# A change to a kernel

A Trainium2 kernel in raw Bass. Each change is traced through the code before it is run; then its result is given, and at the end why.

## The inputs

From the reference program:

~~~python
kernel_name = 'mk_seq_preln_d1_jaxref_r8_251525'
_drawn_inputs = setup_inputs
def setup_inputs(seed: int=0):
    np.random.seed(seed)
    _w = jnp.asarray
    def _L0_attn_setup():
        import jax, jax.numpy as jnp
        import numpy as np
        B, S, IN_DIM, D_MODEL, NUM_HEADS = (4, 256, 128, 128, 16)
        HEAD_DIM = D_MODEL // NUM_HEADS
        CAUSAL = True
        NEG = -9000000000000000.0
        def _xavier(key, shape):
            fan_out, fan_in = shape
            limit = (6.0 / (fan_in + fan_out)) ** 0.5
            return jax.random.uniform(key, shape, jnp.float32, -limit, limit)
        key = jax.random.key(seed)
        ks = jax.random.split(key, 5)
        x = jax.random.normal(ks[0], (B, S, IN_DIM), jnp.float32)
        Wq = _xavier(ks[1], (D_MODEL, IN_DIM))
        Wk = _xavier(ks[2], (D_MODEL, IN_DIM))
        Wv = _xavier(ks[3], (D_MODEL, IN_DIM))
        Wo = _xavier(ks[4], (D_MODEL, D_MODEL))
        bq = jnp.zeros((D_MODEL,), jnp.float32)
        bk = jnp.zeros((D_MODEL,), jnp.float32)
        bv = jnp.zeros((D_MODEL,), jnp.float32)
        bo = jnp.zeros((D_MODEL,), jnp.float32)
        return {'x': x, 'Wq': Wq, 'bq': bq, 'Wk': Wk, 'bk': bk, 'Wv': Wv, 'bv': bv, 'Wo': Wo, 'bo': bo}
    _L0_attn_in = _L0_attn_setup()
    def _L0_ffn_setup():
        import jax, jax.numpy as jnp
        import numpy as np
        B, S, H, I, E = (2, 512, 128, 64, 8)
        key = jax.random.key(seed)
        ks = jax.random.split(key, 5)
        scale_h = 1.0 / np.sqrt(H)
        scale_i = 1.0 / np.sqrt(I)
        return {'hidden_states': jax.random.normal(ks[0], (B, S, H), dtype=jnp.float32), 'gate_w': jax.random.normal(ks[1], (E, H), dtype=jnp.float32) * scale_h, 'w_gate': jax.random.normal(ks[2], (E, I, H), dtype=jnp.float32) * scale_h, 'w_up': jax.random.normal(ks[3], (E, I, H), dtype=jnp.float32) * scale_h, 'w_down': jax.random.normal(ks[4], (E, H, I), dtype=jnp.float32) * scale_i}
    _L0_ffn_in = _L0_ffn_setup()
    _d = {'L0_attn_x': _L0_attn_in['x'], 'L0_attn_Wq': _L0_attn_in['Wq'], 'L0_attn_bq': _L0_attn_in['bq'], 'L0_attn_Wk': _L0_attn_in['Wk'], 'L0_attn_bk': _L0_attn_in['bk'], 'L0_attn_Wv': _L0_attn_in['Wv'], 'L0_attn_bv': _L0_attn_in['bv'], 'L0_attn_Wo': _L0_attn_in['Wo'], 'L0_attn_bo': _L0_attn_in['bo'], 'L0_ffn_gate_w': _L0_ffn_in['gate_w'], 'L0_ffn_w_gate': _L0_ffn_in['w_gate'], 'L0_ffn_w_up': _L0_ffn_in['w_up'], 'L0_ffn_w_down': _L0_ffn_in['w_down']}
    _x0 = _d['L0_attn_x']
    _d['L0_attn_x'] = jax.random.normal(jax.random.fold_in(jax.random.key(seed), 1), (4, 1024, 128), dtype=_x0.dtype)
    del _x0
    return _d
def setup_inputs(seed=0):
    import zlib
    import numpy as np
    out = dict(_drawn_inputs(seed))
    spreads = {'L0_attn_bq': (0.0, 0.1),
     'L0_attn_bk': (0.0, 0.1),
     'L0_attn_bv': (0.0, 0.1),
     'L0_attn_bo': (0.0, 0.1)}
    factors = {}
    for name, (base, spread) in spreads.items():
        noise = np.random.default_rng([zlib.crc32(name.encode()), seed]).standard_normal(out[name].shape)
        drawn = base * np.exp(spread * noise) if base else spread * noise
        out[name] = jnp.asarray(drawn.astype(out[name].dtype))
    for name, factor in factors.items():
        out[name] = (out[name] * factor).astype(out[name].dtype)
    return out
~~~

## The kernel

This version passes the check below. Parts that the changes do not touch are left out, as marked.

~~~python
import concourse.bass as bass
from concourse import mybir
from contextlib import ExitStack
FP32 = mybir.dt.float32
BF16 = mybir.dt.bfloat16
ALU = mybir.AluOpType
ACT = mybir.ActivationFunctionType
AX = mybir.AxisListType
P = 128
BATCH, SEQ, DIM = 4, 1024, 128
HEADS, HD = 16, 8
EXPERTS, INNER = 8, 64
PAIRS = EXPERTS // 2
HALF = 512
TPH = HALF // P
TILES = BATCH * SEQ // P
STEPS = BATCH * SEQ // HALF
# ... lines 18 to 25 left out
SCALE = float(HD) ** -0.5
MASKED = -1e30
LOWEST = -3e38
SLOTS = [(c, j, max(0, P * j - HALF * c), HALF - max(0, P * j - HALF * c))
# ... lines 30 to 32 left out
LOADS = [(i, rg, s, 1) for i, sl in enumerate(SLOTS) if sl[3] > HALF // 2 for s in range(2) for rg in range(2)]
LOADS += [(i, rg, 0, 2) for i, sl in enumerate(SLOTS) if sl[3] <= HALF // 2 for rg in range(2)]
# ... lines 35 to 42 left out
PIECES += [(HALF, 0, [(3, s, 0, True)]) for s in range(2)]
NC0 = len(PIECES)
PIECES.append((2 * P, 0, [(5, s, HALF, True) for s in range(2)]))
PIECES.append((2 * P, 1, [(6, s, HALF, False) for s in range(2)]))
PIECES += [(HALF, 0, [(7, s, HALF, True)]) for s in range(2)]
PIECES += [(HALF, 2, [(qt, s, 0, False)]) for qt in range(4, 8) for s in range(2)]
# ... lines 49 to 54 left out
    seen = {"S": 0, "V": 0, "P": 0}
    for letter in ORDER:
        n = seen.get(letter, 0)
        seen[letter] = n + 1
# ... lines 59 to 75 left out
for half, after in zip(HALVES, HALVES[1:]):
# ... lines 77 to 95 left out
def slot_loaded(u, i):
    return load_at(u, SLOT_LOADS[i][-1]) + 1
def diag_at(u, i):
    return u * len(DIAG) + DIAG.index(i) + 1
def layer_kernel(nc, x, wq_t, wk_t, wv_t, wo_t, bq, bk, bv, bo, gate_t, wg_t, wu_t, wd_t, out):
    split = nc.dram_tensor("split_parts", (2, 3, UNITS, HD, GH * SEQ), BF16, kind="Internal").ap()
    inverse = nc.dram_tensor("inverse_sums", (UNITS * GH, SEQ), FP32, kind="Internal").ap()
    sums = nc.dram_tensor("value_sums", (UNITS, GH, HD + 1, SEQ), FP32, kind="Internal").ap()
    x_tiles = x.rearrange("b (n p) f -> p (b n) f", p=P)
    out_tiles = out.rearrange("b (n p) f -> p (b n) f", p=P)
    ctx = ExitStack()
    with ctx:
        def sb(name, shape, dt=FP32):
            return ctx.enter_context(nc.sbuf_tensor(name, shape, dt))
        def sem(name):
            return ctx.enter_context(nc.semaphore(name))
        w_qkv = sb("w_qkv", [P, 3, DIM])
        w_o = sb("w_o", [P, DIM])
        w_gate = sb("w_gate", [P, EXPERTS])
        w_g = sb("w_g", [P, EXPERTS * INNER])
        w_u = sb("w_u", [P, EXPERTS * INNER])
        w_d = sb("w_d", [P, PAIRS, DIM])
        b_qk = sb("b_qk", [P, 2])
        b_v = sb("b_v", [P, 1])
        b_o = sb("b_o", [P, DIM])
        ident = sb("ident", [P, P])
# ... lines 122 to 128 stand in the diff
        v_all = sb("v_all", [P, BATCH, SEQ // P, UPB * GH, HD + 1])
        stats = sb("stats", [P, 2, TPH, 6])
        moments = sb("moments", [P, 2, TPH, 2])
        spread = sb("spread", [P, 2, TPH])
        rstd = sb("rstd", [P, 2, TPH])
        moments1 = sb("moments1", [P, STEPS, TPH, 2])
        spread1 = sb("spread1", [P, STEPS, TPH])
        rstd1 = sb("rstd1", [P, STEPS, TPH])
        xn = sb("xn", [P, 2, TPH, DIM])
        xn_t = sb("xn_t", [P, 2, HALF])
        qk = sb("qk", [P, 3, 2, 2, HALF])
        rest = sb("rest", [P, 2, 2, HALF])
        part = sb("part", [P, 2, 2, 3, HALF], BF16)
        q_rows = sb("q_rows", [P, 3, 2, SEQ], BF16)
        k_rows = sb("k_rows", [P, 3, 2, SEQ], BF16)
        prob = sb("prob", [P, NB, GH, HALF])
        top_p = sb("top_p", [P, 3, SEQ // P, GH])
        top = sb("top", [P, 2, TPH, GH])
        top_rest = sb("top_rest", [P, 2, TPH, GH])
        top_part = sb("top_part", [P, 2, TPH, 2, 3, 2], BF16)
        top_rows = sb("top_rows", [12, 2, HALF], BF16)
        sum_sb = sb("sum_sb", [P, 2, HALF])
        numer, denom = qk[:, 0, 0, :, :], qk[:, 0, 1, :, :]
        attn = rest[:, 0, :, :]
# ... lines 153 to 161 stand in the diff
        hidden, silu = prob[:, 0, :, :], prob[:, 1, 0:2, :]
        y = sb("y", [P, 2, TPH, DIM])
# ... lines 164 to 169 stand in the diff
            return [sem(name + "_0"), sem(name + "_1")]
        weights_in = sem("weights_in")
        bias_in = sem("bias_in")
        bv_wide_set = sem("bv_wide_set")
        bias_mm = sem("bias_mm")
        bias_set = sem("bias_set")
        qkv_in = sem("qkv_in")
        x_in = [sem(f"x_in_{n}") for n in range(STEPS)]
        k_rows_set = sem("k_rows_set")
        const_set = sem("const_set")
        v_ones_set = sem("v_ones_set")
        top_low_set = sem("top_low_set")
        moments_set = sem("moments_set")
        rstd_set = sem("rstd_set")
        xn_set = pair_of("xn_set")
        turned = pair_of("turned")
        xn_t_set = pair_of("xn_t_set")
        q_mm = pair_of("q_mm")
        k_mm = pair_of("k_mm")
        v_mm = pair_of("v_mm")
        qk_set = pair_of("qk_set")
        part2_set = sem("part2_set")
        part3_set = pair_of("part3_set")
        v_set = pair_of("v_set")
        split_out = pair_of("split_out")
        dve_chain = sem("dve_chain")
        pool_chain = sem("pool_chain")
        rows_in = [sem(f"rows_in_{k}") for k in range(3)]
        top_in = [[sem(f"top_in_{k}_{c}") for c in range(2)] for k in range(3)]
        load_mm = sem("load_mm")
        exp_done = sem("exp_done")
        diag_done = sem("diag_done")
        values_mm = sem("values_mm")
        sum_set = sem("sum_set")
        sum_out = pair_of("sum_out")
        use_mm = sem("use_mm")
        use_free = sem("use_free")
        top_set = sem("top_set")
        top_part_set = sem("top_part_set")
        bo_added = sem("bo_added")
        attn_in = pair_of("attn_in")
        sums_in = sem("sums_in")
        inv_set = sem("inv_set")
        inv_out = sem("inv_out")
        attn_set = sem("attn_set")
        proj_mm = sem("proj_mm")
        moments3 = sem("moments3")
        rstd3 = sem("rstd3")
        xn3 = sem("xn3")
        xn_turned = sem("xn_turned")
# ... lines 220 to 235 stand in the diff
        y_out = pair_of("y_out")
        def hold(eng, s, value):
            if value > 0:
                eng.wait_ge(s, value)
        class Chain:
            def __init__(self, eng, s):
                self.eng, self.s, self.n = eng, s, 0
            def link(self, ins):
                self.n += 1
                ins.then_inc(self.s, 1)
                self.eng.wait_ge(self.s, self.n)
        def load_half(eng, u, rg):
            k = u % 3
            heads = slice(2 * rg * SEQ, (2 * rg + 2) * SEQ)
            for first_row, n in PART_ROWS:
                q_part = {3: 0, 2: 1, 1: 2}[n]
                rows = slice(64 * rg + first_row * HD, 64 * rg + (first_row + n) * HD)
                eng.dma_start(q_rows[rows, k, :, :].rearrange("p s t -> p (s t)"),
                              split[0, q_part, u, :, None, heads].to_broadcast((HD, n, 2 * SEQ))
                              ).then_inc(rows_in[k], 16)
                eng.dma_start(k_rows[rows, k, :, :].rearrange("p s t -> p (s t)"),
                              split[1, 0:n, u, :, heads].rearrange("n d t -> d n t")).then_inc(rows_in[k], 16)
        FRONT = (4, 7, 8)
        block = ctx.enter_context(nc.Block())
        @block.sync
        def _(sp):
# ... lines 262 to 269 left out
            for dst, src in ((b_v[:], bv), (w_o[:], wo_t), (b_o[:], bo.to_broadcast((P, DIM)))):
# ... lines 271 to 273 left out
            def send_parts(b, h, units=range(UPB)):
                sp.wait_ge(part3_set[h], b + 1)
                rows = UPB * b + units.start, UPB * b + units.stop
                sp.dma_start(split[:, :, rows[0]:rows[1], :, :]
                             .rearrange("s n u d (g t) -> (u d g) (s n) t", g=GH)
                             [:, :, h * HALF:(h + 1) * HALF],
# ... lines 280 to 284 left out
            def send_top(u, c):
                k = u % 3
                sp.wait_ge(use_free, USE["turn", u, c] + 1)
                for rg in range(2):
                    sp.dma_start(q_rows[64 * rg + ROWS:64 * rg + ROWS_M, k, :, c * HALF:(c + 1) * HALF],
                                 top_rows[6 * rg:6 * rg + 6, c, :]).then_inc(top_in[k][c], 16)
            def send_sums(u, c):
                sp.wait_ge(sum_set, 2 * u + c + 1)
                for g in range(GH):
                    sp.dma_start(sums[u, g, :, c * HALF:(c + 1) * HALF],
# ... lines 295 to 307 left out
            for dst, src in ((w_gate[:], gate_t), (w_g[:], wg_t), (w_u[:], wu_t),
                             (w_d[:], wd_t.rearrange("(q r) f -> r q f", q=PAIRS))):
                sp.dma_start(dst, src).then_inc(weights_in, 16)
            def step(u, between=None):
# ... lines 312 to 320 left out
                if u + 2 < UNITS:
                    hold(sp, load_mm, load_at(u, 0))
# ... lines 323 to 335 left out
            def load_attn(b, h):
                tokens = slice(h * HALF, (h + 1) * HALF)
                sp.dma_start(numer[:, h, :], sums[b * UPB:(b + 1) * UPB, :, 0:HD, tokens]
                             .rearrange("u g d t -> (u g) d t")).then_inc(attn_in[h], 16)
                sp.dma_start(denom[:, h, :], inverse[b * HEADS:(b + 1) * HEADS, None, tokens]
                             .to_broadcast((HEADS, HD, HALF))).then_inc(attn_in[h], 16)
# ... lines 342 to 382 left out
        def _(pool):
            chain = Chain(pool, pool_chain)
            g = nc.gpsimd
            chain.link(g.memset(ident[:], 0.0))
            chain.link(g.affine_select(out=ident[:], in_=ident[:], pattern=[[-1, P]], base=0,
                                       channel_multiplier=1, compare_op=ALU.not_equal, fill=1.0))
            g.tensor_copy(ident_b[:], ident[:]).then_inc(const_set, 1)
            g.memset(minus_half[:], -0.5).then_inc(const_set, 1)
            def rsqrt(h, dst_sem):
                chain.link(g.tensor_scalar(spread[:, h, :], moments[:, h, :, 1], EPS, None, ALU.add))
                g.tensor_tensor(rstd[:, h, :], spread[:, h, :], minus_half[:, 0:TPH], ALU.pow).then_inc(dst_sem, 1)
            def rsqrt1(n, steps):
                pool.wait_ge(moments_set, n + steps)
                dst = spread1[:, n:n + steps, :].rearrange("p n i -> p (n i)")
                chain.link(g.tensor_scalar(dst, moments1[:, n:n + steps, :, 1].rearrange("p n i -> p (n i)"),
                                           EPS, None, ALU.add))
                g.tensor_tensor(rstd1[:, n:n + steps, :].rearrange("p n i -> p (n i)"), dst,
                                minus_half[:, 0:steps * TPH], ALU.pow).then_inc(rstd_set, 1)
            pool.wait_ge(const_set, 2)
            rsqrt1(0, 1)
            rsqrt1(1, 1)
            chain.link(g.memset(pick[:], 0.0))
            chain.link(g.memset(shade[:], 0.0))
            for rg in range(2):
                rows = slice(64 * rg, 64 * rg + 64)
                for e in range(2):
                    chain.link(g.affine_select(out=pick[rows, e, :], in_=pick[rows, e, :], pattern=[[-1, P]],
                                               base=64 * e, channel_multiplier=1, compare_op=ALU.not_equal,
                                               fill=1.0))
                    chain.link(g.affine_select(out=shade[rows, e, :], in_=shade[rows, e, :], pattern=[[-1, P]],
                                               base=64 * e, channel_multiplier=1, compare_op=ALU.is_ge,
                                               fill=MASKED))
            rsqrt1(2, 2)
            g.memset(v_all[:, :, :, :, HD:HD + 1], 1.0).then_inc(v_ones_set, 1)
            pool.wait_ge(part2_set, 1)
            g.tensor_tensor(part[:, 0, :, 2, :], rest[:, 0, :, :], part[:, 0, :, 1, :],
# ... lines 419 to 430 stand in the diff
                pool.wait_ge(rstd_set, b + 2)
                for h in range(2):
                    pool.wait_ge(turned[h], b)
                    for i in range(TPH):
                        n = 2 * b + h
                        last = g.tensor_scalar(xn[:, h, i, :], x_sb[:, n * TPH + i, :], moments1[:, n, i, 0:1],
                                               rstd1[:, n, i:i + 1], ALU.subtract, ALU.mult)
                    last.then_inc(xn_set[h], 1)
            def take_rest(b, h):
                pool.wait_ge(qk_set[h], 2 * b + 2)
                pool.wait_ge(split_out[h], 16 * (b + 1))
                chain.link(g.tensor_copy(part[:, h, :, 0, :], qk[:, b % 3, h, :, :]))
                chain.link(g.tensor_tensor(rest[:, h, :, :], qk[:, b % 3, h, :, :], part[:, h, :, 0, :], ALU.subtract))
            def take_parts(b, h):
                chain.link(g.tensor_copy(part[:, h, :, 1, :], rest[:, h, :, :]))
                g.tensor_tensor(part[:, h, :, 2, :], rest[:, h, :, :], part[:, h, :, 1, :],
                                ALU.subtract).then_inc(part3_set[h], 1)
            scale(2)
            scale(3)
            def split_top(u, c):
                pool.wait_ge(top_set, 2 * u + c + 1)
                if u:
                    pool.wait_ge(use_mm, USE["turn", u - 1, c] + 1)
                src = top[:, c].rearrange("p i (r s) -> p i r s", r=2)
                rest_of = top_rest[:, c].rearrange("p i (r s) -> p i r s", r=2)
                parts = top_part[:, c]
                chain.link(g.tensor_copy(parts[:, :, :, 0, :], src))
                chain.link(g.tensor_tensor(rest_of, src, parts[:, :, :, 0, :], ALU.subtract))
                chain.link(g.tensor_copy(parts[:, :, :, 1, :], rest_of))
# ... lines 460 to 462 left out
            def add_bo(i):
                for j in range(TPH):
                    last = g.tensor_tensor(x_sb[:, i * TPH + j, :], x_sb[:, i * TPH + j, :], b_o[:], ALU.add)
# ... lines 466 to 487 left out
            def step(u, between=None):
                for i in range(len(SLOTS)):
                    if between:
                        between(i)
                    if i in DIAG:
                        pool.wait_ge(exp_done, slot_loaded(u, i))
                        blockv = prob[:, i % NB, :, 0:P]
                        g.affine_select(out=blockv, in_=blockv, pattern=[[0, GH], [1, P]], base=0,
                                        channel_multiplier=-1, compare_op=ALU.is_ge,
                                        fill=0.0).then_inc(diag_done, 1)
# ... lines 498 to 503 left out
            def weigh(b, h):
                pool.wait_ge(attn_in[h], b * 32 + 32)
                g.tensor_tensor(attn[:, h, :], numer[:, h, :], denom[:, h, :], ALU.mult).then_inc(attn_set, 1)
# ... lines 507 to 523 left out
        def _(act):
            a = nc.scalar
            act.wait_ge(const_set, 2)
            rows = k_rows[:].rearrange("p k s t -> p (k s t)")
            a.activation(rows, minus_half[:, 0:1].to_broadcast((P, 3 * 2 * SEQ)), ACT.Copy, scale=2.0
# ... lines 529 to 533 left out
            def copy_xn(b, h):
                bank = made(("xn_t", b, h), turned)
                hold(act, v_mm[h], b)
                a.activation(xn_t[:, h, :], ps[:, bank, :], ACT.Copy).then_inc(xn_t_set[h], 1)
            def copy_side(b, h, side):
# ... lines 539 to 541 left out
                a.activation(qk[:, b % 3, h, side, :], ps[:, bank, :], ACT.Identity,
                             bias=b_qk[:, side:side + 1]).then_inc(qk_set[h], 1)
            def copy_v(b, h):
                bank = made(("v", b, h), v_mm)
                a.activation(v_all[:, b, h * TPH:(h + 1) * TPH, :, 0:HD],
                             ps[:, bank, :].rearrange("p (j g d) -> p j g d", j=TPH, d=HD),
                             ACT.Copy).then_inc(v_set[h], 1)
# ... lines 549 to 567 left out
            load_half(act, 0, 1)
            for e in EARLY[3:]:
                take(e)
            def take_sums(u, c):
                act.wait_ge(values_mm, slot_at(u, LAST[c]) + 1)
                hold(act, sum_out[c], 64 * u)
                a.activation(sum_sb[:, c, :], ps[:, BANK_V, :], ACT.Copy).then_inc(sum_set, 1)
            def step(u, between=None):
                for n, (i, rg, s, heads) in enumerate(LOADS):
                    cols = SLOTS[i][3]
                    act.wait_ge(load_mm, load_at(u, n) + 1)
                    if n == SLOT_LOADS[i][0]:
                        hold(act, values_mm, slot_at(u, i) - NB + 1)
                    g0 = 2 * rg + s
                    a.activation(prob[:, i % NB, g0:g0 + heads, 0:cols],
                                 ps[:, load_at(u, n) % 3, 0:heads * cols].rearrange("p (s t) -> p s t", s=heads),
                                 ACT.Exp, scale=SCALE).then_inc(exp_done, 1)
                    if n == SLOT_LOADS[i][-1]:
                        if i == 1 and u:
                            take_sums(u - 1, 1)
                        if i == LAST[0] + 2:
                            take_sums(u, 0)
                        if between:
                            between(i)
            for u in range(UNITS - 1):
                step(u)
# ... lines 594 to 606 stand in the diff
            def lead_in(i):
# ... lines 608 to 621 stand in the diff
                more = n < STEPS
                back(n4, 0)
                if more:
# ... lines 625 to 635 stand in the diff
            chain = Chain(dve, dve_chain)
            v = nc.vector
            def count_moments(src, h, done):
                for i in range(TPH):
                    last = v.bn_stats(stats[:, h, i, :], src(i))
                chain.link(last)
                for i in range(TPH):
                    last = v.bn_aggr(moments[:, h, i, :], stats[:, h, i, :])
                last.then_inc(done, 1)
            def normalise(src, h, done):
                for i in range(TPH):
                    last = v.tensor_scalar(xn[:, h, i, :], src(i), moments[:, h, i, 0:1], rstd[:, h, i:i + 1],
                                           ALU.subtract, ALU.mult)
                last.then_inc(done, 1)
            def x_of(b, h):
                return lambda i: x_sb[:, b * (2 * TPH) + h * TPH + i, :]
            def measure(n):
                dve.wait_ge(x_in[n], 16)
                for i in range(TPH):
                    last = v.bn_stats(stats[:, n % 2, i, :], x_sb[:, n * TPH + i, :])
                chain.link(last)
                for i in range(TPH):
                    last = v.bn_aggr(moments1[:, n, i, :], stats[:, n % 2, i, :])
                last.then_inc(moments_set, 1)
            def scale(b, h):
                hold(dve, turned[h], b)
                dve.wait_ge(rstd_set, h + 1 if b == 0 else 3)
                for i in range(TPH):
                    n = 2 * b + h
                    last = v.tensor_scalar(xn[:, h, i, :], x_sb[:, n * TPH + i, :], moments1[:, n, i, 0:1],
                                           rstd1[:, n, i:i + 1], ALU.subtract, ALU.mult)
                last.then_inc(xn_set[h], 1)
            def take_parts(h):
                dve.wait_ge(qk_set[h], 2)
                chain.link(v.tensor_copy(part[:, h, :, 0, :], qk[:, 0, h, :, :]))
                chain.link(v.tensor_tensor(rest[:, h, :, :], qk[:, 0, h, :, :], part[:, h, :, 0, :],
# ... lines 672 to 675 left out
                else:
                    chain.link(second)
# ... lines 678 to 682 left out
            scale(0, 0)
            scale(0, 1)
# ... lines 685 to 687 left out
            v.tensor_copy(xs[:, 0, 0, :], b_v[:].to_broadcast((P, DIM))).then_inc(bv_wide_set, 1)
            take_parts(0)
            scale(1, 0)
            take_parts(1)
            scale(1, 1)
            dve.wait_ge(bias_mm, 1)
            v.tensor_tensor(b_o[:], b_o[:], ps[:, 4, 0:DIM], ALU.add).then_inc(bias_set, 1)
# ... lines 695 to 697 left out
            def piece(n, r):
                width, place, blocks = PIECES[n]
                banks = ps[:, pair_banks(r), :]
                if width == P:
                    qts = slice(blocks[0][0], blocks[2][0] + 1, blocks[2][0] - blocks[0][0])
                    return v.tensor_reduce(
                        top_p[:, place, qts, :].rearrange("p x (r s) -> p r x s", r=2),
                        banks.rearrange("p r (x s t) -> p r x s t", x=2, s=2), AX.X, ALU.max)
                qt, s = blocks[0][0], blocks[0][1]
                if width == 2 * P:
                    return v.tensor_reduce(top_p[:, place, qt, :],
                                           banks.rearrange("p r (s t) -> p (r s) t", s=2), AX.X, ALU.max)
                return v.tensor_reduce(top_p[:, place, qt, s:s + 3:2], banks, AX.X, ALU.max)
            def turn(c, r):
                src = ps[0:12, pair_banks(r).start, :].bitcast(BF16)[:, 0:HALF]
                return v.tensor_copy(top_rows[:, c, :], src)
            def join(u, c):
                if u:
                    dve.wait_ge(top_part_set, 2 * (u - 1) + c + 1)
                v.tensor_reduce(top[:, c].rearrange("p i g -> p (i g)"),
                                top_p[:, 0:2 + c, c * TPH:(c + 1) * TPH, :].rearrange("p r i g -> p (i g) r"),
                                AX.X, ALU.max).then_inc(top_set, 1)
            def take(e):
                kind, u, n = e
                r = USE[e]
                if kind == "turn" and u:
                    dve.wait_ge(top_in[(u - 1) % 3][n], 32 * ((u - 1) // 3 + 1))
                if kind == "piece" and n in (0, NC0) and u:
                    dve.wait_ge(top_set, 2 * (u - 1) + 2)
                dve.wait_ge(use_mm, r + 1)
                ins = piece(n, r) if kind == "piece" else turn(n, r)
                ins.then_inc(use_free, 1)
                if kind == "piece" and n in (NC0 - 1, NP - 1):
                    dve.wait_ge(use_free, USE[e] + 1)
                    join(u, 0 if n == NC0 - 1 else 1)
            def invert(b0, b1):
                v.reciprocal(inv[:, b0:b1], inv[:, b0:b1]).then_inc(inv_set, 1)
            for e in LEAD:
                if e[0] in ("piece", "turn"):
                    take(e)
            for u in range(UNITS):
                if u == UNITS - 1:
                    dve.wait_ge(const_set, 4)
                    dve.wait_ge(sums_in, 16 * (BATCH - 1))
                    invert(0, BATCH - 1)
# ... lines 743 to 748 stand in the diff
                dve.wait_ge(bo_added, n)
                dve.wait_ge(proj_mm, n)
                chain.link(v.tensor_tensor(x1_of(b, h), ps[:, BANK_PROJ, :].rearrange("p (n f) -> p n f", n=TPH),
                                           x1_of(b, h), ALU.add))
                count_moments(x_of(b, h), h, moments3)
                dve.wait_ge(rstd3, n)
                normalise(x_of(b, h), h, xn3)
            def route(n, h):
                dve.wait_ge(logit_mm, n)
                logits = ps[:, BANK_ROUTE, 0:TPH * EXPERTS].rearrange("p (n e) -> p n e", n=TPH)
                v.tensor_reduce(best[:, h, :], logits, AX.X, ALU.max).then_inc(best_set, 1)
                dve.wait_ge(best_set, n)
# ... lines 761 to 778 stand in the diff
                dve.wait_ge(down_mm, n)
                hold(dve, y_out[h], b * 16)
                v.tensor_tensor(y[:, h, :, :], ps[:, BANK_DOWN, :].rearrange("p (n f) -> p n f", n=TPH),
                                x1_of(b, h), ALU.add).then_inc(y_set, 1)
# ... lines 783 to 800 stand in the diff
        @block.tensor
        def _(pe):
            mm = nc.tensor.matmul
            pe.wait_ge(const_set, 2)
            def turn_tiles(src, bank):
                for i in range(TPH):
                    last = nc.tensor.transpose(ps[:, bank, i * P:(i + 1) * P], src[:, i, :], ident[:])
                return last
            def turn1(b, h, bank):
                pe.wait_ge(xn_set[h], b + 1)
                return turn_tiles(xn[:, h], bank)
            def project(b, h, side, bank):
                pe.wait_ge(xn_t_set[h], b + 1)
                return mm(ps[:, bank, :], w_qkv[:, side, :], xn_t[:, h, :], start=True, stop=True)
            def project_v(b, h, bank):
                pe.wait_ge(xn_t_set[h], b + 1)
                for i in range(TPH):
                    last = mm(ps[:, bank, i * P:(i + 1) * P], xn_t[:, h, i * P:(i + 1) * P],
                              w_qkv[:, 2, :], start=True, stop=True)
                return last
            for n in range(64):
                mm(ps[:, 3, 0:P], ident_b[:], ident_b[:], start=True, stop=True)
            turn1(0, 0, 0).then_inc(turned[0], 1)
            turn1(0, 1, 4).then_inc(turned[1], 1)
            pe.wait_ge(qkv_in, 16 * 5)
# ... lines 826 to 846 left out
            mm(ps[:, 4, 0:DIM], xs[:, 0, 0, :], w_o[:], start=True, stop=True).then_inc(bias_mm, 1)
# ... lines 848 to 854 left out
            def piece(u, n, r):
# ... lines 856 to 859 left out
                for m, (qt, s, k0, _) in enumerate(blocks):
                    for rg in range(2):
                        rows = slice(64 * rg, 64 * rg + ROWS)
                        last = mm(ps[:, first_bank + rg, m * width:(m + 1) * width],
# ... lines 864 to 866 left out
                if masked[0]:
                    for e in range(2):
                        for rg in range(2):
                            rows = slice(64 * rg, 64 * rg + 64)
                            dst = (ps[:, first_bank + rg, :].rearrange("p (m t) -> p m t", t=width)
                                   [:, :, width - P + 64 * e:width])
                            last = mm(dst, pick[rows, e, :],
                                      shade[rows, e, None, 64 * e:P].to_broadcast((64, len(blocks), P - 64 * e)),
                                      start=False, stop=True, skip_group_check=True)
                return last
            def turn(c, r):
                bank_b = ps[0:12, pair_banks(r).start, :].bitcast(BF16)
                for i in range(TPH):
                    last = nc.tensor.transpose(bank_b[:, i * P:(i + 1) * P],
                                               top_part[:, c, i].rearrange("p r n s -> p (r n s)"), ident_b[:])
                return last
            def use(e):
# ... lines 884 to 889 left out
                hold(pe, use_free, r - 1)
                ins = piece(u, n, r) if kind == "piece" else turn(n, r)
                ins.then_inc(use_mm, 1)
            def load(u, n):
                i, rg, s, heads = LOADS[n]
                c, j, q0, cols = SLOTS[i]
# ... lines 896 to 899 left out
                hold(pe, exp_done, l - 2)
                rows = slice(64 * rg, 64 * rg + ROWS_M)
                for m in range(heads):
                    last = mm(ps[:, l % 3, m * cols:(m + 1) * cols],
                              k_rows[rows, k, s + m, j * P:(j + 1) * P],
                              q_rows[rows, k, s + m, c * HALF + q0:(c + 1) * HALF],
                              start=True, stop=True)
                last.then_inc(load_mm, 1)
            def values(u, i):
                c, j, q0, n = SLOTS[i]
                b, first_head = u // UPB, (u % UPB) * GH
                if j == 0:
                    hold(pe, sum_set, 2 * u + c)
# ... lines 913 to 915 left out
                    pe.wait_ge(exp_done, slot_loaded(u, i))
                for g in range(GH):
                    last = mm(ps[32 * g:32 * g + HD + 1, BANK_V, q0:HALF], v_all[:, b, j, first_head + g, :],
                              prob[:, i % NB, g, 0:n], start=(j == 0), stop=(i == LAST[c]))
                last.then_inc(values_mm, 1)
            for e in LEAD:
                if e[0] in ("piece", "turn"):
                    use(e)
                else:
                    early(*e)
            pe.wait_ge(xn_t_set[1], BATCH)
            pe.wait_ge(qk_set[1], 2 * BATCH)
            pe.wait_ge(v_set[1], BATCH)
            def project3(n, h):
                pe.wait_ge(attn_set, n)
                for i in range(TPH):
                    last = mm(ps[:, BANK_PROJ, i * P:(i + 1) * P], attn[:, h, i * P:(i + 1) * P], w_o[:],
                              start=True, stop=True)
                last.then_inc(proj_mm, 1)
            def turn_xn(n, h):
                pe.wait_ge(xn3, n)
                turn_tiles(xn[:, h], BANK_TURN).then_inc(xn_turned, 1)
            def logits(n, h):
                pe.wait_ge(xn_t3, n)
                for i in range(TPH):
# ... lines 941 to 966 stand in the diff
                hold(pe, y_set, n - 1)
                for i in range(TPH):
                    for pr in range(PAIRS):
                        last = mm(ps[:, BANK_DOWN, i * P:(i + 1) * P], hidden[:, pr, i * P:(i + 1) * P],
                                  w_d[:, pr, :], start=(pr == 0), stop=(pr == PAIRS - 1))
                last.then_inc(down_mm, 1)
            def lead_in(i):
                if i == FRONT[0]:
                    pe.wait_ge(const_set, 4)
                    pe.wait_ge(use_free, len(USES))
                    pe.wait_ge(weights_in, 16 * 4)
                    project3(1, 0)
                if i == FRONT[1]:
                    turn_xn(1, 0)
                if i == FRONT[2]:
                    logits(1, 0)
                    project3(2, 1)
            for u in range(UNITS):
                for e in ORDERS[u]:
                    if e[0] == "load":
                        load(u, e[2])
                    elif e[0] == "values":
                        values(e[1], e[2])
                        if e[1] == UNITS - 1:
# ... lines 991 to 1015 stand in the diff
           L0_attn_bo, L0_ffn_gate_w, L0_ffn_w_gate, L0_ffn_w_up, L0_ffn_w_down):
    import numpy as np
    import concourse.bacc as bacc
    from concourse.bass_utils import run_bass_kernel_spmd
    def t(w):
        return np.ascontiguousarray(np.asarray(w).T)
    def by_unit(w):
        return np.ascontiguousarray(w.reshape(-1, HEADS // GH, GH, HD).transpose(0, 1, 3, 2)).reshape(-1, DIM)
    rows = EXPERTS * INNER
    given = {
        "x": np.asarray(L0_attn_x),
        "wq_t": by_unit(t(L0_attn_Wq)), "wk_t": by_unit(t(L0_attn_Wk)), "wv_t": t(L0_attn_Wv), "wo_t": t(L0_attn_Wo),
        "bq": by_unit(np.asarray(L0_attn_bq)).reshape(DIM, 1), "bk": by_unit(np.asarray(L0_attn_bk)).reshape(DIM, 1),
        "bv": np.asarray(L0_attn_bv).reshape(DIM, 1), "bo": np.asarray(L0_attn_bo).reshape(1, DIM),
        "gate_t": t(L0_ffn_gate_w),
        "wg_t": t(np.asarray(L0_ffn_w_gate).reshape(rows, DIM)),
        "wu_t": t(np.asarray(L0_ffn_w_up).reshape(rows, DIM)),
        "wd_t": np.ascontiguousarray(np.asarray(L0_ffn_w_down).transpose(0, 2, 1)).reshape(rows, DIM),
    }
    nc = bacc.Bacc("TRN2", target_bir_lowering=False, num_devices=1)
    args = [nc.dram_tensor(n, a.shape, FP32, kind="ExternalInput").ap() for n, a in given.items()]
    out = nc.dram_tensor("out", (BATCH, SEQ, DIM), FP32, kind="ExternalOutput").ap()
    layer_kernel(nc, *args, out)
    r = run_bass_kernel_spmd(nc, [given], core_ids=[0])
    return r.results[0]["out"]
~~~

## The check

Each version is built for the chip and then run in the instruction-level simulator with its race detector on. The run must end, and the outputs must be finite and agree with the reference within bounds. A version can fail by a data race, a semaphore race, a deadlock, NaN or inf, wrong values, a read of memory that it has not written, or a refusal by the build. The simulator fills memory that was never written with NaN and refuses most reads of bytes that still belong to an earlier tile. The race detector takes semaphore waits and drains, with what follows from them, as order. Queue order serves between TensorE's matmuls and transposes, except in the row-tile case below; on another engine it does not order a compute instruction's write after an earlier compute instruction's read, whatever the distance. It also counts as data races, when nothing orders them, two engines on one PSUM bank and 32-partition quadrant, reads included; two matmuls from different row tiles of one tiling mode into one bank and quadrant; and two Pool instructions in which different Q7 cores both read or both write the same 16 partitions, the cores being counted from each operand's start partition. A wait on an engine's compute instruction covers its earlier compute instructions. Most reads of SBUF or PSUM bytes last written under another tensor's name are refused, padding included.

## Change 1, to the kernel above

~~~diff
--- before.py
+++ after.py
@@ -122,7 +122,7 @@
         ident_b = sb("ident_b", [P, P], BF16)
         pick = sb("pick", [P, 2, P], BF16)
         shade = sb("shade", [P, 2, P], BF16)
-        shut = sb("shut", [EXPERTS, EXPERTS * INNER], BF16)
+        rank_of = sb("rank_of", [P, PAIRS])
         ramp = sb("ramp", [P, TPH, EXPERTS])
         minus_half = sb("minus_half", [P, 2 * TPH])
         x_sb = sb("x_sb", [P, TILES, DIM])
@@ -153,9 +153,8 @@
         inv = sb("inv", [P, BATCH, INV_COLS])
         best = sb("best", [P, 2, TPH])
         hit = sb("hit", [P, 2, TPH, EXPERTS])
-        first = sb("first", [P, 2, TPH])
-        refused = sb("refused", [P, 2, TPH, EXPERTS], BF16)
-        refused_t = sb("refused_t", [EXPERTS, HALF], BF16)
+        rank = sb("rank", [P, 2, TPH], BF16)
+        rank_b = sb("rank_b", [P, 2, HALF])
         weight = sb("weight", [P, 2, TPH])
         xs = sb("xs", [P, 2, TPH, DIM])
         xs_t = sb("xs_t", [P, 2, HALF])
@@ -164,6 +163,7 @@
         ps = ctx.enter_context(nc.psum_tensor("ps", [P, 8, HALF], FP32))
         BANK_V = 3
         BANK_PROJ, BANK_TURN, BANK_ROUTE, BANK_GATE, BANK_UP, BANK_DOWN = 5, 6, 7, (0, 1), (2, 4), 3
+        BANK_RANK = BANK_GATE[0]
         def pair_banks(r):
             return slice(4 + 2 * (r % 2), 6 + 2 * (r % 2))
         def pair_of(name):
@@ -220,16 +220,18 @@
         xn_t3 = sem("xn_t3")
         logit_mm = sem("logit_mm")
         best_set = sem("best_set")
-        tanh_set = sem("tanh_set")
-        refused_set = sem("refused_set")
-        refused_turned = sem("refused_turned")
-        refused_t_set = sem("refused_t_set")
+        act_chain = sem("act_chain")
+        rank_of_set = sem("rank_of_set")
+        rank_set = sem("rank_set")
+        rank_mm = sem("rank_mm")
+        rank_b_set = sem("rank_b_set")
         xs_set = sem("xs_set")
         xs_turned = sem("xs_turned")
         xs_t_set = sem("xs_t_set")
         gate_mm = sem("gate_mm")
         up_mm = sem("up_mm")
         silu_set = sem("silu_set")
+        chosen_set = sem("chosen_set")
         hidden_set = sem("hidden_set")
         down_mm = sem("down_mm")
         y_set = sem("y_set")
@@ -419,12 +421,7 @@
                             ALU.subtract).then_inc(part3_set[0], 1)
             for e in range(EXPERTS):
                 last = g.memset(ramp[:, :, e:e + 1], float(EXPERTS - e))
-            last.then_inc(const_set, 1)
-            chain.link(g.memset(shut[:], MASKED))
-            chain.link(g.affine_select(out=shut[:], in_=shut[:], pattern=[[1, EXPERTS * INNER]], base=0,
-                                       channel_multiplier=-INNER, compare_op=ALU.is_ge, fill=0.0))
-            g.affine_select(out=shut[:], in_=shut[:], pattern=[[-1, EXPERTS * INNER]], base=INNER - 1,
-                            channel_multiplier=INNER, compare_op=ALU.is_ge, fill=0.0).then_inc(const_set, 1)
+            last.then_inc(const_set, 2)
             rsqrt1(4, 2)
             rsqrt1(6, 2)
             def scale(b):
@@ -594,13 +591,19 @@
             def copy_xn3(n, h):
                 act.wait_ge(xn_turned, n)
                 a.activation(xn_t[:, h, :], ps[:, BANK_TURN, :], ACT.Copy).then_inc(xn_t3, 1)
-            def tanh(n, h):
+            def weigh_rows(n, h):
                 act.wait_ge(best_set, n)
-                a.activation(weight[:, h, :], best[:, h, :], ACT.Tanh, scale=0.5).then_inc(tanh_set, 1)
-            def copy_refused(n):
-                act.wait_ge(refused_turned, n)
-                a.activation(refused_t[:], ps[0:EXPERTS, BANK_ROUTE, :].bitcast(BF16)[:, HALF:],
-                             ACT.Copy).then_inc(refused_t_set, 1)
+                a.activation(weight[:, h, :], best[:, h, :], ACT.Tanh, scale=0.5).then_inc(act_chain, 1)
+                act.wait_ge(act_chain, 2 * n - 1)
+                a.activation(weight[:, h, :], weight[:, h, :], ACT.Copy, scale=0.5, bias=0.5).then_inc(act_chain, 1)
+                act.wait_ge(act_chain, 2 * n)
+                for i in range(TPH):
+                    last = a.activation(xs[:, h, i, :], xn[:, h, i, :], ACT.Copy, scale=weight[:, h, i:i + 1])
+                last.then_inc(xs_set, 1)
+            def copy_rank(n, h):
+                act.wait_ge(rank_mm, n)
+                hold(act, hidden_set, 4 * (n - 2))
+                a.activation(rank_b[:, h, :], ps[:, BANK_RANK, :], ACT.Copy).then_inc(rank_b_set, 1)
             def copy_xs(n, h):
                 act.wait_ge(xs_turned, n)
                 a.activation(xs_t[:, h, :], ps[:, BANK_TURN, :], ACT.Copy).then_inc(xs_t_set, 1)
@@ -608,14 +611,14 @@
                 if i == FRONT[1] + 1:
                     copy_xn3(1, 0)
                 if i == FRONT[2] + 1:
-                    tanh(1, 0)
+                    weigh_rows(1, 0)
             step(UNITS - 1, lead_in)
             take_sums(UNITS - 1, 1)
             def back(n4, pr):
                 act.wait_ge(gate_mm, n4 + pr + 1)
                 hold(act, hidden_set, n4 + pr - 1)
                 a.activation(silu[:, pr % 2, :], ps[:, BANK_GATE[pr % 2], :], ACT.Silu).then_inc(silu_set, 1)
-            copy_refused(1)
+            copy_rank(1, 0)
             copy_xs(1, 0)
             for n in range(1, STEPS + 1):
                 n4, h = 4 * (n - 1), (n - 1) % 2
@@ -625,11 +628,11 @@
                     copy_xn3(n + 1, 1 - h)
                 back(n4, 1)
                 if more:
-                    tanh(n + 1, 1 - h)
+                    weigh_rows(n + 1, 1 - h)
                 back(n4, 2)
                 back(n4, 3)
                 if more:
-                    copy_refused(n + 1)
+                    copy_rank(n + 1, 1 - h)
                     copy_xs(n + 1, 1 - h)
         @block.vector
         def _(dve):
@@ -743,6 +746,9 @@
                 for e in ORDERS[u]:
                     if e[0] in ("piece", "turn"):
                         take(e)
+            for e in range(EXPERTS):
+                last = v.memset(rank_of[INNER * (e % 2):INNER * (e % 2 + 1), e // 2:e // 2 + 1], float(EXPERTS - e))
+            last.then_inc(rank_of_set, 1)
             def x1_of(b, h):
                 return x_sb[:, b * (2 * TPH) + h * TPH:b * (2 * TPH) + (h + 1) * TPH, :]
             def residual(n, b, h):
@@ -761,18 +767,16 @@
                 chain.link(v.tensor_tensor(hit[:, h], logits,
                                            best[:, h, :, None].to_broadcast((P, TPH, EXPERTS)), ALU.is_equal))
                 chain.link(v.tensor_tensor(hit[:, h], hit[:, h], ramp[:], ALU.mult))
-                chain.link(v.tensor_reduce(first[:, h, :], hit[:, h], AX.X, ALU.max))
-                v.tensor_tensor(refused[:, h], hit[:, h],
-                                first[:, h, :, None].to_broadcast((P, TPH, EXPERTS)),
-                                ALU.not_equal).then_inc(refused_set, 1)
-                dve.wait_ge(tanh_set, n)
-                chain.link(v.tensor_scalar(weight[:, h, :], weight[:, h, :], 0.5, 0.5, ALU.mult, ALU.add))
-                for i in range(TPH):
-                    last = v.tensor_scalar(xs[:, h, i, :], xn[:, h, i, :], weight[:, h, i:i + 1], None, ALU.mult)
-                last.then_inc(xs_set, 1)
+                v.tensor_reduce(rank[:, h, :], hit[:, h], AX.X, ALU.max).then_inc(rank_set, 1)
+            def choose(n, h, pr):
+                n_pr = 4 * (n - 1) + pr + 1
+                dve.wait_ge(rank_b_set, n)
+                dve.wait_ge(silu_set, n_pr)
+                v.scalar_tensor_tensor(silu[:, pr % 2, :], rank_b[:, h, :], rank_of[:, pr:pr + 1],
+                                       silu[:, pr % 2, :], ALU.is_equal, ALU.mult).then_inc(chosen_set, 1)
             def back(n4, pr):
                 dve.wait_ge(up_mm, n4 + pr + 1)
-                dve.wait_ge(silu_set, n4 + pr + 1)
+                dve.wait_ge(chosen_set, n4 + pr + 1)
                 v.tensor_tensor(hidden[:, pr, :], ps[:, BANK_UP[pr % 2], :], silu[:, pr % 2, :],
                                 ALU.mult).then_inc(hidden_set, 1)
             def finish(n, b, h):
@@ -783,18 +787,22 @@
             residual(1, 0, 0)
             route(1, 0)
             residual(2, 0, 1)
+            dve.wait_ge(rank_of_set, 1)
             for n in range(1, STEPS + 1):
                 b, h = divmod(n - 1, 2)
                 n4 = 4 * (n - 1)
                 if n == 3:
                     dve.wait_ge(sums_in, 16 * BATCH)
                     invert(BATCH - 1, BATCH)
+                choose(n, h, 0)
                 back(n4, 0)
+                choose(n, h, 1)
                 back(n4, 1)
                 if n < STEPS:
                     route(n + 1, 1 - h)
-                back(n4, 2)
-                back(n4, 3)
+                for pr in (2, 3):
+                    choose(n, h, pr)
+                    back(n4, pr)
                 if n + 2 <= STEPS:
                     residual(n + 2, b + 1, h)
                 finish(n, b, h)
@@ -941,26 +949,26 @@
                     last = mm(ps[:, BANK_ROUTE, i * EXPERTS:(i + 1) * EXPERTS], xn_t[:, h, i * P:(i + 1) * P],
                               w_gate[:], start=True, stop=True)
                 last.then_inc(logit_mm, 1)
-            def turn_refused(n, h):
-                pe.wait_ge(refused_set, n)
-                turned_rows = ps[0:EXPERTS, BANK_ROUTE, :].bitcast(BF16)[:, HALF:]
-                for i in range(TPH):
-                    last = nc.tensor.transpose(turned_rows[:, i * P:(i + 1) * P], refused[:, h, i, :], ident_b[:])
-                last.then_inc(refused_turned, 1)
+            def spread_rank(n, h):
+                pe.wait_ge(rank_set, n)
+                hold(pe, silu_set, 4 * (n - 1) - 1)
+                for i in range(TPH):
+                    last = mm(ps[:, BANK_RANK, i * P:(i + 1) * P], rank[:, h, i:i + 1].to_broadcast((P, P)),
+                              ident_b[:], start=True, stop=True)
+                last.then_inc(rank_mm, 1)
             def turn_xs(n, h):
                 pe.wait_ge(xs_set, n)
                 turn_tiles(xs[:, h], BANK_TURN).then_inc(xs_turned, 1)
-            def back(n, n4, h, pr):
+            def gate(n, n4, h, pr):
                 if pr == 0:
+                    pe.wait_ge(rank_b_set, n)
                     pe.wait_ge(xs_t_set, n)
-                    pe.wait_ge(refused_t_set, n)
-                cols = slice(pr * P, (pr + 1) * P)
                 hold(pe, silu_set, n4 + pr - 1)
-                gate = ps[:, BANK_GATE[pr % 2], :]
-                mm(gate, w_g[:, cols], xs_t[:, h, :], start=True, stop=False)
-                mm(gate, shut[:, cols], refused_t[:], start=False, stop=True).then_inc(gate_mm, 1)
+                mm(ps[:, BANK_GATE[pr % 2], :], w_g[:, pr * P:(pr + 1) * P], xs_t[:, h, :], start=True, stop=True
+                   ).then_inc(gate_mm, 1)
+            def up(n4, h, pr):
                 hold(pe, hidden_set, n4 + pr - 1)
-                mm(ps[:, BANK_UP[pr % 2], :], w_u[:, cols], xs_t[:, h, :], start=True, stop=True
+                mm(ps[:, BANK_UP[pr % 2], :], w_u[:, pr * P:(pr + 1) * P], xs_t[:, h, :], start=True, stop=True
                    ).then_inc(up_mm, 1)
             def down(n, n4):
                 pe.wait_ge(hidden_set, n4 + PAIRS)
@@ -991,25 +999,29 @@
                             lead_in(e[2])
                     else:
                         use(e)
-            turn_refused(1, 0)
-            turn_xs(1, 0)
             pe.wait_ge(exp_done, load_at(UNITS, 0))
             pe.wait_ge(sum_set, 2 * UNITS)
+            spread_rank(1, 0)
+            turn_xs(1, 0)
             for n in range(1, STEPS + 1):
                 n4, h = 4 * (n - 1), (n - 1) % 2
                 more = n < STEPS
-                back(n, n4, h, 0)
+                gate(n, n4, h, 0)
+                gate(n, n4, h, 1)
                 if more:
                     turn_xn(n + 1, 1 - h)
-                back(n, n4, h, 1)
+                up(n4, h, 0)
+                gate(n, n4, h, 2)
                 if more:
                     logits(n + 1, 1 - h)
-                back(n, n4, h, 2)
-                back(n, n4, h, 3)
+                up(n4, h, 1)
+                gate(n, n4, h, 3)
+                up(n4, h, 2)
+                up(n4, h, 3)
                 if n + 2 <= STEPS:
                     project3(n + 2, h)
                 if more:
-                    turn_refused(n + 1, 1 - h)
+                    spread_rank(n + 1, 1 - h)
                     turn_xs(n + 1, 1 - h)
                 down(n, n4)
 def kernel(L0_attn_x, L0_attn_Wq, L0_attn_bq, L0_attn_Wk, L0_attn_bk, L0_attn_Wv, L0_attn_bv, L0_attn_Wo,
~~~

### Trace

1. The hunks, in order.
 - `shut` goes; `rank_of` [128,4] fp32 comes.
 - `first`, `refused` and `refused_t` go; `rank` (bf16) and `rank_b` (fp32, [P,2,512]) come.
 - `BANK_RANK` is bank 0.
 - Four semaphores go and six come.
 - Pool loses the `shut` fill, and the `ramp` memset adds 2 to `const_set`.
 - ACT gains `weigh_rows` (weight and `xs`) and `copy_rank`.
 - DVE gains the `rank_of` memsets and `choose`, which edits `silu` in place.
 - PE gains `spread_rank`, loses the `shut` matmul, and splits `back` into `gate` and `up` in a new order.

2. Constants. `const_set` had 2 + 1 + 1 = 4; now it has 2 + 2 = 4. Visible waits are for 2 and 4. The 4 now rests on the last `ramp` memset, which covers the seven before it, and `shut` has no reader left. The Trainium skill's quick reference says that compute semaphores increment by 1, yet nothing printed shows an increment of 2 being refused. The removed links protected `shut` only; the `pick` and `shade` links remain. Left-out waits on `const_set` cannot be judged.

3. Values. `hit*ramp` reduced by max gives 8-e for the first hit, exact in bf16. Max adds nothing up, and these values are exact in bf16, so a bf16 output loses nothing here. `spread_rank` computes lhsT.T @ ident with lhsT[k,m] = rank[k], so out[m,n] = rank[n] on all 128 partitions. Both operands are bf16 and the output is 128 fp32 columns in bank 0. The four `start=True` matmuls use disjoint columns and none accumulates, so clearing bits harms nothing. `rank_of` at partition q, column pr holds 8-(2pr+q//64), and `w_g` column pr*128+q belongs to that same expert. Equality yields 1 only for the chosen expert; the others give 0*silu, with finite silu. `down` then sums all pairs as before.

4. Operands. The memsets start at partitions 0 and 64. `scalar_tensor_tensor` has `rank_b`, `silu` and the [P,1] scalar in SBUF, all at partition 0, so its inputs share a quadrant. ACT Copy takes immediate scale and bias, or a per-partition scale; the ScalarE page allows immediates or [128,1] pointers. Pool touches no PSUM.

5. `act_chain`: for n=1, tanh gives 1 and waits for 1, Copy gives 2 and waits for 2. For n=8 it is 15 and 16. Each wait names ACT's own latest increment. Is `weight[:,h]` of n-2 still being read when tanh n writes? The readers carry `xs_set`, PE `turn_xs(n-2)` waits for that, and ACT `copy_xs(n-2)` waited for `xs_turned`. Closed, and the same wait frees `xs[:,h]`.

6. `xs[:,0,0]` once held the wide `b_v`, written by DVE and read by PE's bias matmul. DVE waits for `bias_mm` 1, and ACT's first `xs` write follows `best_set` 1, a later DVE instruction. Ordered.

7. `xn` has a new reader, ACT. Can `normalise` in `residual(n+2)` overwrite `xn[:,h]` early? DVE runs it after `choose(n,...)`, which waited for `rank_b_set` n. `copy_rank(n)` stands behind `weigh_rows(n)` on ACT, and a wait covers earlier ACT work. For n=1, `residual(2)` touches slot 1 and `residual(3)` follows `choose(1)`. ACT's read of fresh `xn` is covered because `best_set` n is later on DVE than `normalise`.

8. `hit` and `rank` reuse: `route(n+2)` runs in trip n+1, after `rank_b_set` n, which follows `rank_mm` n and hence `rank_set` n. The earlier read of `hit` and PE's read of `rank` are both finished. `best` was read by tanh before `copy_rank(n)`, so it is covered too.

9. `rank_b[:,h]`: `copy_rank(n)` holds `hidden_set` 4(n-2). For n=3 that is 4, reached after `back` pair 3 of trip 1, which waited for chosen 4. All four `choose` reads are done.

10. Bank 0. For n=1 the moved `exp_done` wait now precedes `spread_rank`, so no exp reads it. For n=2 the hold is silu 3, the last bank 0 gate (pair 2) of trip 1. `gate(n,...,0)` waits for `rank_b_set` n, so ACT has finished its copy. Pair 1 uses bank 1 with silu n4; pairs 2 and 3 hold n4+1 and n4+2. Up banks 2 and 4 hold hidden n4-1, n4, n4+1, n4+2, each matching the reader two pairs earlier.

11. Banks 6 and 7. `turn_xs(n)` follows `xs_set` n, behind `copy_xn3(n)` on ACT. `turn_xn(n+1)` follows `gate` pair 0, which waited for `xs_t_set` n. `logits(n+1)` follows the `rank_set` n wait, so DVE has read bank 7. The old `xs_t[:,h]` readers, `gate(n-2)` and `up(n-2)`, precede `rank_mm` n on PE, which ACT waits for before `copy_xs(n)`.

12. `silu` in place: ACT sets silu k, `choose` waits k, chosen k, DVE `back` waits k, hidden k. ACT's rewrite of the same half at k+2 holds hidden k. Two reads and one write are enclosed. `hidden` is rewritten only after `finish` waited for `down_mm`.

13. Can trip n lock? PE: gate0, gate1, turn_xn (xn3 n+1 came in an earlier trip), up0, gate2 needs silu n4+1. ACT back0 needs only gate0, then copies xn, feeding logits. up1 needs hidden n4, already there. DVE back1 and `route(n+1)` run, giving `best_set`, so `weigh_rows` proceeds, then ACT back2 with hidden n4+1. gate3, up2, up3 follow. `project3(n+2)` precedes `spread_rank(n+1)`, whose `rank_set` and silu 4n-1 come from work already supplied. `copy_rank(n+1)` holds hidden 4(n-1), passed. `down` gets hidden n4+4. Trip 8 skips the `more` parts on all three engines. At the start, ACT needs `best_set` 1 at slot 9 and PE issues logits at slot 8; DVE has only memsets added.

14. Space: about +4128 and -2208 bytes per partition, under 2 KiB of growth. NB is not shown, so the total cannot be formed.

15. Every new access found has a closing wait. The riskiest is ACT's new read of `xn`, closed by `dve.wait_ge(rank_b_set, n)`. What remains is builder treatment of the bf16 reduce output and the increment of 2, neither shown to fail. The forecast is a pass.

Verdict before the run: it passes the check (chance of passing: 85 in 100).

### Result

The version passed the check. It also gave the right result on a Trainium2 chip.

## Why change 1 passed

A near version failed with a data race:

~~~text
RaceCondition: Serialization hazard (Pool instruction with Q7 core 4 writing SBUF partitions 64-79 then Pool instruction with Q7 core 0 writing SBUF partitions 64-79): the earlier instruction is Pool instruction #35 and engine Pool is only synchronized with Pool instructions through #24 when the current instruction issues; two Q7 cores both reading, or both writing, the same 16 SBUF partitions at the same time can corrupt data and hang the Pool engine (seen on trn2 hardware). Make the Pool engine wait for the earlier instruction's completion before it issues the current one.
Earlier instruction:
[cut]
~~~

From that version to this one:

~~~diff
--- before.py
+++ after.py
@@ -222,4 +222,5 @@
         best_set = sem("best_set")
         act_chain = sem("act_chain")
+        rank_of_set = sem("rank_of_set")
         rank_set = sem("rank_set")
         rank_mm = sem("rank_mm")
@@ -421,8 +422,5 @@
             for e in range(EXPERTS):
                 last = g.memset(ramp[:, :, e:e + 1], float(EXPERTS - e))
-            last.then_inc(const_set, 1)
-            for e in range(EXPERTS):
-                last = g.memset(rank_of[INNER * (e % 2):INNER * (e % 2 + 1), e // 2:e // 2 + 1], float(EXPERTS - e))
-            last.then_inc(const_set, 1)
+            last.then_inc(const_set, 2)
             rsqrt1(4, 2)
             rsqrt1(6, 2)
@@ -749,4 +747,7 @@
                     if e[0] in ("piece", "turn"):
                         take(e)
+            for e in range(EXPERTS):
+                last = v.memset(rank_of[INNER * (e % 2):INNER * (e % 2 + 1), e // 2:e // 2 + 1], float(EXPERTS - e))
+            last.then_inc(rank_of_set, 1)
             def x1_of(b, h):
                 return x_sb[:, b * (2 * TPH) + h * TPH:b * (2 * TPH) + (h + 1) * TPH, :]
@@ -787,4 +788,5 @@
             route(1, 0)
             residual(2, 0, 1)
+            dve.wait_ge(rank_of_set, 1)
             for n in range(1, STEPS + 1):
                 b, h = divmod(n - 1, 2)
~~~

The easiest place to break was the fill of `rank_of`, whose memsets for odd `e` start at partition 64. The near version filled it on Pool, directly after the `ramp` memsets and with no `chain.link`.

The message gives the rule: Pool instruction #35 had Q7 core 4 writing partitions 64-79. A later one had core 0 writing the same partitions, while Pool was synchronized only through #24. Cores count from the start partition, so the earlier one starts at 0 and spans more than 64 partitions, likely a `ramp` memset. The later one is likely the `e = 1` fill, `rank_of[64:128, 0:1]`. They write different tensors; sharing partitions is enough. The GPSIMD page agrees that consecutive Pool instructions are no barrier between cores.

This version has `last = v.memset(rank_of[...])`. VectorE has no Q7 cores, and the Pool instructions printed after `ramp` start at partition 0. The older half-height fills of `pick` and `shade` stay on Pool, but each is inside `chain.link`, which waits for completion.

The move creates a VectorE write followed by a VectorE read as a pointer scalar. The VectorE page says DRAIN does not make that safe. `last.then_inc(rank_of_set, 1)` with `dve.wait_ge(rank_of_set, 1)` before the first `choose` orders it; the last memset covers the other seven.

The trace in hindsight. The forecast was right, but the trace closed only part of the risk. Steps 5 to 12 soundly order `weight`, `xn`, `rank_b`, bank 0 and `silu`. No step weighs which engine fills `rank_of`, or quotes the `rank_of_set` wait, so step 15's "Every new access found has a closing wait" omits that read.

Step 13 is false twice. "ACT back0 needs only gate0": it also holds `hidden_set` n4-1, which is 3 for n=2. "xn3 n+1 came in an earlier trip": for n=1 it comes from `residual(2, 0, 1)`, before the loop. The progress argument survives both.

The result settles step 15's doubts on the bf16 reduce output and the increment of 2, and the space total left open in step 14. Step 2 left unseen `const_set` waits open.

To carry over. When a small constant fill starts at a nonzero partition, check its engine: on Pool, count Q7 cores from each start partition and look for a completion wait against neighbouring fills, even of other tensors. On VectorE, look for the semaphore wait before its first read as a pointer scalar.
